# A change to a kernel

A Trainium2 kernel in raw Bass. Each change is traced through the code before it is run; then its result is given, and at the end why.

## The inputs

The reference program's inputs, by name, type and shape:

~~~text
x: float32 [3125, 64]
src: int32 [100000]
dst: int32 [100000]
edge_type_100: int32 [100000]
L0_gnn_W1: float32 [64, 64]
L0_gnn_b1: float32 [64]
L0_gnn_g1: float32 [64]
L0_gnn_be1: float32 [64]
L0_gnn_rm1: float32 [64]
L0_gnn_rv1: float32 [64]
L0_gnn_W2: float32 [64, 64]
L0_gnn_b2: float32 [64]
L0_gnn_g2: float32 [64]
L0_gnn_be2: float32 [64]
L0_gnn_rm2: float32 [64]
L0_gnn_rv2: float32 [64]
L1_gnn_W1: float32 [128, 128]
L1_gnn_b1: float32 [128]
L1_gnn_W2: float32 [128, 64]
L1_gnn_b2: float32 [64]
L2_gnn_init_rel: float32 [100, 64]
L2_gnn_c1_w_in: float32 [64, 128]
L2_gnn_c1_w_out: float32 [64, 128]
L2_gnn_c1_w_loop: float32 [64, 128]
L2_gnn_c1_w_rel: float32 [64, 128]
L2_gnn_c1_loop_rel: float32 [1, 64]
L2_gnn_c1_bias: float32 [128]
L2_gnn_c1_gamma: float32 [128]
L2_gnn_c1_beta: float32 [128]
L2_gnn_c2_w_in: float32 [128, 64]
L2_gnn_c2_w_out: float32 [128, 64]
L2_gnn_c2_w_loop: float32 [128, 64]
L2_gnn_c2_w_rel: float32 [128, 64]
L2_gnn_c2_loop_rel: float32 [1, 128]
L2_gnn_c2_bias: float32 [64]
L2_gnn_c2_gamma: float32 [64]
L2_gnn_c2_beta: float32 [64]
L3_gnn_W: float32 [64, 64]
L3_gnn_b: float32 [64]
L3_gnn_gamma: float32 [64]
L3_gnn_beta: float32 [64]
~~~

## The kernel

This version passes the check below. Parts that the changes do not touch are left out, as marked.

~~~python
from contextlib import ExitStack
import numpy as np
import concourse.bass as bass
from concourse import mybir
F32 = mybir.dt.float32
# ... lines 6 to 11 stand in the diff
P = 128
NODES = 3125
BLOCKS = 25
LO = NODES // BLOCKS
D = 64
EDGES = 100000
HALF = EDGES // 2
HP = P // 2
COLS = -(-HALF // HP)
LAST = HALF - (HP - 1) * COLS
BUCKETS = 2 * BLOCKS
TILES = HALF // P + HALF // P + BUCKETS + 2
GROUP = 4
GROUPS = TILES // GROUP
SLOTS = TILES * P
BANK = 512
BANKS = -(-NODES // BANK)
RELS = 100
# ... lines 30 to 35 stand in the diff
assert TILES % GROUP == 0 and TILES % CH == 0 and STEPS * 2 * SCATTER == COLS
assert HALF // P * 2 + 1 + BUCKETS <= TILES
def dft(d):
    n = np.arange(d)[:, None] * np.arange(d // 2)[None, :] * (2 * np.pi / d)
# ... lines 40 to 68 left out
        self.sem = ctx.enter_context(nc.semaphore(name))
        self.base = 0
class Chain:
    def __init__(self, eng, signal):
        self.eng, self.of, self.n, self.turn = eng, signal, signal.base, 0
    def __call__(self, ins):
        self.n += 1
        ins.then_inc(self.of.sem, 1)
        self.eng.wait_ge(self.of.sem, self.n + self.turn)
# ... lines 78 to 80 left out
    def close(self):
        self.of.base = self.n
def gnn_stack(nc, a, out):
    ctx = ExitStack()
    with ctx:
        used = {}
        def sb(name, shape, dt, c=ctx):
            used[name] = used.get(name, 0) + 1
            if used[name] > 1:
                name = f"{name}_{used[name]}"
            return c.enter_context(nc.sbuf_tensor(name, shape, dt))
        def signal(name):
            return Signal(ctx, nc, name)
        psum = ctx.enter_context(nc.psum_tensor("psum", [P, 8 * BANK], F32))
        load = signal("load")
        store = signal("store")
        vec = signal("vec")
        act_step = signal("act_step")
        pe_step = signal("pe_step")
        pool_step = signal("pool_step")
        passed = signal("passed")
# ... lines 102 to 107 stand in the diff
        loop_d = {d: nc.dram_tensor(f"loop_term{d}", [LO, BLOCKS * d], F32, kind="Internal").ap()
                  for d in (64, 128)}
        cst = sb("cst", [P, 3 * P + 8 + BLOCKS], F32)
        ident, before = cst[:, 0:P], cst[:, P:2 * P]
        iota = cst[:, 2 * P:3 * P]
# ... lines 113 to 115 left out
        lo_s = sb("lo_s", [P, TILES + GROUP], F32)
        gidx_s = sb("gidx_s", [P, TILES + 2 * GROUP], I32)
        bucket_r = sb("bucket_r", [1, GROUP + TILES], I16)
        deg_half = sb("deg_half", [LO, BUCKETS], F32)
        deg_in = sb("deg_in", [LO, BLOCKS], F32)
        ones_f = sb("ones_f", [P, P], F32)
# ... lines 122 to 128 stand in the diff
        rel2 = sb("rel2", [RELS, 2 * D], F32)
        sort = ExitStack()
        with sort:
            src_i = sb("src_i", [P, COLS], I32, sort)
            dst_i = sb("dst_i", [P, COLS], I32, sort)
            typ_i = sb("typ_i", [P, COLS], I32, sort)
            src_f = sb("src_f", [P, COLS], F32, sort)
            key = sb("key", [P, COLS], F32, sort)
            tmp = sb("tmp", [P, COLS], F32, sort)
            run = sb("run", [P, COLS], F32, sort)
            rank = sb("rank", [P, COLS], F32, sort)
            mask = sb("mask", [P, COLS], F32, sort)
            rec = sb("rec", [P, COLS, 4], F32, sort)
            row_i = sb("row_i", [P, COLS], I32, sort)
            cnt = sb("cnt", [P, BLOCKS], F32, sort)
            tot = sb("tot", [P, BLOCKS, 2], F32, sort)
            tot_i = sb("tot_i", [P, BLOCKS, 2], I32, sort)
            nt = sb("nt", [P, BLOCKS, 2], F32, sort)
            incl = sb("incl", [P, BLOCKS, 2], F32, sort)
# ... lines 148 to 153 stand in the diff
            with nc.Block() as block:
# ... lines 155 to 167 stand in the diff
            with nc.Block() as block:
                @block.sync
                def _(sp):
                    sp.dma_start(cst[:], a["const_small"]).then_inc(load.sem, 16)
                    n = 1
                    for t, name in ((src_i, "src"), (dst_i, "dst"), (typ_i, "edge_type_100")):
                        for h in range(2):
                            at = a[name][h * HALF:(h + 1) * HALF]
                            full = at[0:(HP - 1) * COLS].rearrange("(p c) -> p c", c=COLS)
                            rest = at[(HP - 1) * COLS:HALF].rearrange("(p c) -> p c", p=1)
                            sp.dma_start(t[h * HP:h * HP + HP - 1, :], full).then_inc(load.sem, 16)
                            sp.dma_start(t[h * HP + HP - 1:h * HP + HP, 0:LAST], rest).then_inc(load.sem, 16)
                            n += 2
                    sp.dma_start(rec_d[0:SLOTS, :].rearrange("(p t) w -> p (t w)", p=P),
                                 empty[:].rearrange("p t w -> p (t w)")).then_inc(store.sem, 16)
                    sp.wait_ge(load.sem, load.base + 16 * n)
                    sp.wait_ge(store.sem, store.base + 16)
                    load.base += 16 * n
                    store.base += 16
            with nc.Block() as block:
                @block.vector
# ... lines 189 to 201 stand in the diff
                    link(v.tensor_scalar(run[:], tmp[:], 1.0, None, ALU.mult))
                    link(v.tensor_scalar(base[:, 0:1], in_half[1], float(NODES), None, ALU.mult))
                    link(v.tensor_scalar(rec[:, :, 1], run[:], base[:, 0:1], None, ALU.add))
# ... lines 205 to 216 left out
            with nc.Block() as block:
                @block.tensor
                def _(pe):
                    nc.tensor.matmul(psum[:, 0:BLOCKS], before, cnt[:], start=True, stop=True)
                    for h in range(2):
                        last = nc.tensor.matmul(psum[:, BANK * (h + 1):BANK * (h + 1) + BLOCKS],
                                                in_half[h].to_broadcast([P, P]), cnt[:],
                                                start=True, stop=True)
                    last.then_inc(pe_step.sem, 1)
                @block.vector
                def _(dve):
                    link = Chain(dve, vec)
                    v = nc.vector
                    dve.wait_ge(pe_step.sem, pe_step.base + 1)
# ... lines 231 to 236 left out
                    link(v.tensor_copy(nt[:], tot_i[:]))
                    link(v.tensor_scalar(nt[:], nt[:], 1.0, None, ALU.max))
                    flat = nt[:].rearrange("p k h -> p (k h)")
# ... lines 240 to 245 stand in the diff
                    link(v.tensor_scalar(base[:], incl[:, :, 0], in_half[0], float(P), ALU.mult, ALU.mult))
                    link(v.tensor_scalar(base2[:], incl[:, :, 1], in_half[1], float(P), ALU.mult, ALU.mult))
                    link(v.tensor_tensor(base[:], base[:], base2[:], ALU.add))
# ... lines 249 to 271 left out
            with nc.Block() as block:
                @block.vector
                def _(dve):
                    def stage(h, first):
# ... lines 276 to 287 stand in the diff
                        for h in range(2):
                            pool.wait_ge(st_made.sem, k * 4 + 2 * h + 2)
                            pool.sem_inc(passed.sem)
                            for c in range(SCATTER):
                                nc.gpsimd.indirect_dma_start(
                                    rec_d, bass.IndirectOffsetOnAxis(ap=st_row[h][:, c:c + 1], axis=0),
                                    st_rec[h][:, c, :], None).then_inc(st_sent[h].sem, 16)
# ... lines 295 to 308 stand in the diff
                    sp.dma_start(rec_s[:].rearrange("p t w -> p (t w)"),
                                 rec_d[0:SLOTS, :].rearrange("(p t) w -> p (t w)", p=P)).then_inc(load.sem, 16)
                    sp.wait_ge(load.sem, load.base + 16)
                    load.base += 16
            with nc.Block() as block:
                @block.vector
                def _(dve):
# ... lines 316 to 318 left out
                    link(v.memset(lo_s[:], -1.0))
                    link(v.tensor_copy(lo_s[:, 0:TILES], rec_s[:, :, 0]))
                    link(v.memset(gidx_s[:], 0))
# ... lines 322 to 428 stand in the diff
        projected, evacuated = signal("projected"), signal("evacuated")
        with nc.Block() as block:
            @block.vector
            def _(dve):
# ... lines 433 to 454 stand in the diff
            with nc.Block() as block:
                @block.vector
                def _(dve):
                    link = Chain(dve, vec)
                    v = nc.vector
                    link(v.tensor_copy(parts[:, :, 0:D], h))
                    link(v.tensor_tensor(rem[:], h, parts[:, :, 0:D], ALU.subtract))
                    link(v.tensor_copy(parts[:, :, D:2 * D], rem[:]))
                    link(v.tensor_tensor(parts[:, :, 2 * D:3 * D], rem[:], parts[:, :, D:2 * D], ALU.subtract))
                    link.close()
            with nc.Block() as block:
                @block.tensor
                def _(pe):
                    with pe.Fori(0, BLOCKS // BLOCKS5) as i:
                        pe.wait_ge(agg_out.sem, i * BLOCKS5 + agg_out.base)
                        for k in range(BLOCKS5):
                            for s in range(BLOCKS):
                                mm = nc.tensor.matmul(psum[0:LO, k * BANK:k * BANK + 3 * D],
# ... lines 473 to 475 left out
                            mm.then_inc(agg_done.sem, 1)
                @block.vector
                def _(dve):
                    with dve.Fori(0, BLOCKS // BLOCKS5) as i:
                        for k in range(BLOCKS5):
                            dve.wait_ge(agg_done.sem, i * BLOCKS5 + k + 1 + agg_done.base)
                            nc.vector.tensor_reduce(
                                res[:, bass.ds(i * BLOCKS5 + k, 1), :].rearrange("p a f -> p (a f)"),
                                psum[0:LO, k * BANK:k * BANK + 3 * D].rearrange("p (c f) -> p f c", c=3),
                                AX.X, ALU.add).then_inc(agg_out.sem, 1)
                    dve.wait_ge(agg_out.sem, agg_out.base + BLOCKS)
            agg_done.base += BLOCKS
            agg_out.base += BLOCKS
        def project(ins, K, ws, res, M):
            C = len(ins)
            with ExitStack() as c:
                stage = sb("stage", [LO, C, BLOCKS5, K], F32, c)
                turn = sb("turn", [K, BLOCKS5, C * LO], F32, c)
                with nc.Block() as block:
                    @block.scalar
                    def _(act):
                        with act.Fori(0, BLOCKS // BLOCKS5) as i:
                            act.wait_ge(turned.sem, i * BLOCKS5 + turned.base)
                            for n in range(C):
                                nc.scalar.copy(stage[:, n, :, :], ins[n][:, bass.ds(i * BLOCKS5, BLOCKS5), :]).then_inc(staged.sem, 1)
                            for k in range(BLOCKS5):
                                act.wait_ge(turned.sem, i * BLOCKS5 + k + 1 + turned.base)
                                act.wait_ge(projected.sem, i * BLOCKS5 + projected.base)
                                nc.scalar.copy(turn[:, k, :], psum[0:K, k * BANK:k * BANK + C * LO]).then_inc(copied.sem, 1)
                    @block.tensor
                    def _(pe):
                        with pe.Fori(0, BLOCKS // BLOCKS5) as i:
                            pe.wait_ge(staged.sem, i * C + C + staged.base)
                            pe.wait_ge(copied.sem, i * BLOCKS5 + copied.base)
                            pe.sem_inc(passed.sem)
                            for k in range(BLOCKS5):
                                for n in range(C):
                                    mm = nc.tensor.transpose(psum[0:K, k * BANK + n * LO:k * BANK + (n + 1) * LO],
                                                             stage[:, n, k, :], ident[0:LO, 0:LO])
                                mm.then_inc(turned.sem, 1)
                            pe.wait_ge(evacuated.sem, i + evacuated.base)
                            for k in range(BLOCKS5):
                                pe.wait_ge(copied.sem, i * BLOCKS5 + k + 1 + copied.base)
                                for n in range(C):
                                    mm = nc.tensor.matmul(psum[0:LO, 5 * BANK + k * P:5 * BANK + k * P + M],
# ... lines 521 to 524 left out
                    def _(dve):
                        with dve.Fori(0, BLOCKS // BLOCKS5) as i:
                            dve.wait_ge(projected.sem, i * BLOCKS5 + BLOCKS5 + projected.base)
                            nc.vector.tensor_copy(
                                res[:, bass.ds(i * BLOCKS5, BLOCKS5), :],
                                psum[0:LO, 5 * BANK:5 * BANK + BLOCKS5 * P].rearrange("p (k m) -> p k m", m=P)[:, :, 0:M],
                            ).then_inc(evacuated.sem, 1)
                        dve.wait_ge(evacuated.sem, evacuated.base + BLOCKS // BLOCKS5)
# ... lines 533 to 544 left out
                def _(dve):
                    link = Chain(dve, vec)
                    steps(nc.vector, link)
                    link.close()
# ... lines 549 to 551 left out
                def _(act):
                    link = Chain(act, act_step)
                    link(step())
                    link.close()
# ... lines 556 to 558 left out
                def _(sp):
                    for dst, src in pairs:
                        sp.dma_start(dst, src).then_inc(load.sem, 16)
                    sp.wait_ge(load.sem, load.base + 16 * len(pairs))
            load.base += 16 * len(pairs)
        def store_all(pairs):
            with nc.Block() as block:
                @block.sync
                def _(sp):
                    for dst, src in pairs:
                        sp.dma_start(dst, src).then_inc(store.sem, 16)
                    sp.wait_ge(store.sem, store.base + 16 * len(pairs))
# ... lines 571 to 593 left out
        def batch_norm(y, m, gamma, beta):
            with ExitStack() as c:
# ... lines 596 to 598 left out
                def total(src, finish):
                    vector_steps(lambda v, link: link(v.tensor_reduce(part_sum[:], src.rearrange("p b m -> p m b"), AX.X, ALU.add)))
                    with nc.Block() as block:
                        @block.tensor
                        def _(pe):
                            nc.tensor.matmul(psum[0:LO, 0:m], ones_f[0:LO, 0:LO], part_sum[:],
                                             start=True, stop=True).then_inc(pe_step.sem, 1)
                        @block.vector
                        def _(dve):
                            dve.wait_ge(pe_step.sem, pe_step.base + 1)
                            link = Chain(dve, vec)
                            finish(nc.vector, link)
                            link.close()
# ... lines 612 to 619 left out
                def scale(v, link):
                    link(v.tensor_tensor(stat[:], stat[:], gamma, ALU.mult))
                    link(v.tensor_tensor(y, y, over_nodes(stat[:], m), ALU.mult))
# ... lines 623 to 629 stand in the diff
            w = sb("l0_w", [D, 2, D], F32, c)
            load_all([(vs[:, i, :], row(f"L0_gnn_{n}", D)) for i, n in enumerate(vectors)]
                     + [(w[:, i, :], a[f"L0_gnn_W{i + 1}"]) for i in range(2)])
            at = {n: vs[:, i, :] for i, n in enumerate(vectors)}
# ... lines 634 to 692 left out
        RING = 4
# ... lines 694 to 699 left out
        def edge_pass(d, acc, rel_parts):
            W = 3 * d // 2
            RS = 2 * d
# ... lines 703 to 864 left out
                def _(pe):
                    for j, (to, lhs, rhs, turned_) in enumerate(jobs):
                        k, m = to.shape
                        where = psum[0:k, j * BANK:j * BANK + m]
                        mm = nc.tensor.transpose(where, lhs, rhs) if turned_ else \
                            nc.tensor.matmul(where, lhs, rhs, start=True, stop=True)
                        mm.then_inc(pe_step.sem, 1)
                @block.vector
                def _(dve):
                    link = Chain(dve, vec)
                    for j, (to, *_) in enumerate(jobs):
                        k, m = to.shape
                        dve.wait_ge(pe_step.sem, pe_step.base + j + 1)
                        link(nc.vector.tensor_copy(to, psum[0:k, j * BANK:j * BANK + m]))
                    link.close()
            pe_step.base += len(jobs)
        load_all([(rel[:], a["L2_gnn_init_rel"])])
        def comp_layer(c, n, d, m, feats, rel_in, res, rel_next):
            W = 3 * d // 2
# ... lines 884 to 1008 left out
~~~

## The check

Each version is built for the chip and then run in the instruction-level simulator with its race detector on. The run must end, and the outputs must be finite and agree with the reference within bounds. A version can fail by a data race, a semaphore race, a deadlock, NaN or inf, wrong values, a read of memory that it has not written, or a refusal by the build. The simulator fills memory that was never written with NaN and refuses most reads of bytes that still belong to an earlier tile.

## Change 1, to the kernel above

~~~diff
--- before.py
+++ after.py
@@ -6,6 +6,7 @@
 BF16 = mybir.dt.bfloat16
 I32 = mybir.dt.int32
 I16 = mybir.dt.int16
+U16 = mybir.dt.uint16
 ALU = mybir.AluOpType
 ACT = mybir.ActivationFunctionType
 AX = mybir.AxisListType
@@ -30,6 +31,9 @@
 CH = 104
 NCH = TILES // CH
 EPS = 1e-5
+QUAD = 4
+VR = 3
+SHIFT = 8
 SCATTER = 23
 STEPS = COLS // (2 * SCATTER)
 BLOCKS5 = 5
@@ -102,6 +106,8 @@
         rec_d = nc.dram_tensor("sorted_edges", [SLOTS + P, 4], F32, kind="Internal").ap()
         typ_d = nc.dram_tensor("sorted_types", [TILES + 2 * GROUP, P], BF16, kind="Internal").ap()
         adj_d = nc.dram_tensor("adj_saved", [LO, BLOCKS * NODES], BF16, kind="Internal").ap()
+        quads_d = nc.dram_tensor("fours", [1, (TILES + QUAD) * 4], U16, kind="Internal").ap()
+        bank_d = nc.dram_tensor("tile_banks", [2, TILES], F32, kind="Internal").ap()
         x_d = nc.dram_tensor("x_saved", [LO, BLOCKS * D], F32, kind="Internal").ap()
         table_d = {d: nc.dram_tensor(f"gather_table{d}", [2 * NODES, d], F32, kind="Internal").ap()
                    for d in (64, 128)}
@@ -122,7 +128,10 @@
         one_col = cst[:, 3 * P + 3:3 * P + 4]
         ones_b = sb("ones_b", [P, 1], BF16)
         first_tile_i = sb("first_tile_i", [1, BUCKETS + 2], I32)
-        x = sb("x", [LO, BLOCKS, D], F32)
+        first_tile_f = sb("first_tile_f", [P, BLOCKS], F32)
+        start_col = sb("start_col", [P, 1], F32)
+        x_room = sb("x", [P, max(BLOCKS * D, 2 * (TILES + QUAD))], F32)
+        x = x_room[0:LO, 0:BLOCKS * D].rearrange("p (s d) -> p s d", s=BLOCKS)
         dinv = sb("dinv", [LO, BLOCKS], F32)
         dinv_half = sb("dinv_half", [LO, BLOCKS, 2], F32)
         rel = sb("rel", [RELS, D], F32)
@@ -148,6 +157,14 @@
             base = sb("base", [P, BLOCKS], F32, sort)
             base2 = sb("base2", [P, BLOCKS], F32, sort)
             empty = sb("empty", [P, TILES, 4], F32, sort)
+            dst_lo = sb("dst_lo", [P, COLS], F32, sort)
+            dst_block = sb("dst_block", [P, COLS], F32, sort)
+            zero_b = sb("zero_b", [P, P], BF16, sort)
+            oh_slo = [sb(f"oh_slo{h}", [P, SCATTER, LO], BF16, sort) for h in range(2)]
+            oh_sbk = [sb(f"oh_sbk{h}", [P, SCATTER, BUCKETS], BF16, sort) for h in range(2)]
+            oh_dlo = [sb(f"oh_dlo{h}", [P, SCATTER, LO], BF16, sort) for h in range(2)]
+            oh_dbk = [sb(f"oh_dbk{h}", [P, SCATTER, BLOCKS], BF16, sort) for h in range(2)]
+            deg_made, deg_used = signal("deg_made"), signal("deg_used")
             st_rec = [sb(f"st_rec{h}", [P, SCATTER, 4], F32, sort) for h in range(2)]
             st_row = [sb(f"st_row{h}", [P, SCATTER], I32, sort) for h in range(2)]
             st_made, st_sent = signal("staged"), [signal(f"sent{h}") for h in range(2)]
@@ -155,13 +172,14 @@
                 @block.vector
                 def _(dve):
                     link = Chain(dve, vec)
-                    for t, v in ((src_i, -1), (dst_i, 0), (typ_i, 0)):
+                    for t, v in ((src_i, -1), (dst_i, -1), (typ_i, 0)):
                         link(nc.vector.memset(t[:], v))
                     link(nc.vector.memset(empty[:, :, 0], -1.0))
                     link(nc.vector.memset(empty[:, :, 1], 0.0))
                     link(nc.vector.memset(empty[:, :, 2], float(P - 1)))
                     link(nc.vector.memset(empty[:, :, 3], 0.0))
                     link(nc.vector.memset(rank[:], 0.0))
+                    link(nc.vector.memset(zero_b[:], 0.0))
                     link(nc.vector.memset(ones_f[:], 1.0))
                     link(nc.vector.memset(ones_b[:], 1.0))
                     link.close()
@@ -189,13 +207,17 @@
                 def _(dve):
                     link = Chain(dve, vec)
                     v = nc.vector
+                    def divide(n, lo, block):
+                        link(v.tensor_scalar(row_i[:], n, 1.0 / BLOCKS, 0.02, ALU.mult, ALU.add))
+                        link(v.tensor_copy(tmp[:], row_i[:]))
+                        link(v.scalar_tensor_tensor(key[:], tmp[:], -float(BLOCKS), n, ALU.mult, ALU.add))
+                        link(v.tensor_scalar(mask[:], key[:], 0.0, None, ALU.is_lt))
+                        link(v.tensor_tensor(lo, tmp[:], mask[:], ALU.subtract))
+                        link(v.scalar_tensor_tensor(block, mask[:], float(BLOCKS), key[:], ALU.mult, ALU.add))
+                    link(v.tensor_copy(src_f[:], dst_i[:]))
+                    divide(src_f[:], dst_lo[:], dst_block[:])
                     link(v.tensor_copy(src_f[:], src_i[:]))
-                    link(v.tensor_scalar(row_i[:], src_f[:], 1.0 / BLOCKS, 0.02, ALU.mult, ALU.add))
-                    link(v.tensor_copy(tmp[:], row_i[:]))
-                    link(v.scalar_tensor_tensor(key[:], tmp[:], -float(BLOCKS), src_f[:], ALU.mult, ALU.add))
-                    link(v.tensor_scalar(mask[:], key[:], 0.0, None, ALU.is_lt))
-                    link(v.tensor_tensor(rec[:, :, 0], tmp[:], mask[:], ALU.subtract))
-                    link(v.scalar_tensor_tensor(run[:], mask[:], float(BLOCKS), key[:], ALU.mult, ALU.add))
+                    divide(src_f[:], rec[:, :, 0], run[:])
                     link(v.tensor_scalar(mask[:], src_f[:], 0.0, None, ALU.is_lt))
                     link(v.scalar_tensor_tensor(key[:], mask[:], 100.0, run[:], ALU.mult, ALU.add))
                     link(v.tensor_copy(tmp[:], dst_i[:]))
@@ -240,6 +262,7 @@
                     link(v.tensor_tensor_scan(incl[:].rearrange("p k h -> p (k h)"), flat, flat,
                                               0.0, ALU.add, ALU.bypass))
                     link(v.tensor_tensor(incl[:], incl[:], nt[:], ALU.subtract))
+                    link(v.tensor_copy(first_tile_f[:], incl[:, :, 0]))
                     link(v.memset(first_tile_i[:], TILES))
                     link(v.tensor_copy(first_tile_i[:, 0:BUCKETS],
                                        incl[0:1].rearrange("p k h -> p (k h)")))
@@ -276,12 +299,44 @@
                         at = bass.ds(first + h * SCATTER, SCATTER)
                         nc.vector.tensor_copy(st_row[h][:], row_i[:, at]).then_inc(st_made.sem, 1)
                         nc.vector.tensor_copy(st_rec[h][:], rec[:, at, :]).then_inc(st_made.sem, 1)
+                    def one_hots(h, first, n):
+                        dve.wait_ge(deg_used.sem, n)
+                        at = bass.ds(first + h * SCATTER, SCATTER)
+                        for to, of, size in ((oh_slo, rec[:, at, 0:1], LO), (oh_sbk, rec[:, at, 3:4], BUCKETS),
+                                             (oh_dlo, dst_lo[:, at].rearrange("p (g a) -> p g a", a=1), LO),
+                                             (oh_dbk, dst_block[:, at].rearrange("p (g a) -> p g a", a=1), BLOCKS)):
+                            ins = nc.vector.tensor_tensor(
+                                to[h][:], iota[:, 0:size].rearrange("p (a l) -> p a l", a=1).to_broadcast([P, SCATTER, size]),
+                                of.to_broadcast([P, SCATTER, size]), ALU.is_equal)
+                        ins.then_inc(deg_made.sem, 1)
+                    dve.sem_inc(deg_used.sem, 2)
                     for h in range(2):
                         stage(h, 0)
+                    for h in range(2):
+                        one_hots(h, 0, h + 1)
                     with dve.Fori(1, STEPS) as k:
                         for h in range(2):
                             dve.wait_ge(st_sent[h].sem, k * (16 * SCATTER))
                             stage(h, k * (2 * SCATTER))
+                            one_hots(h, k * (2 * SCATTER), k * 2 + (h + 1))
+                    dve.wait_ge(deg_used.sem, 2 * STEPS + 2)
+                    nc.vector.tensor_copy(deg_half[:], psum[0:LO, 0:BUCKETS]).then_inc(deg_made.sem, 1)
+                    nc.vector.tensor_copy(deg_in[:], psum[0:LO, BANK:BANK + BLOCKS]).then_inc(deg_made.sem, 1)
+                    dve.wait_ge(deg_made.sem, 2 * STEPS + 2)
+                @block.tensor
+                def _(pe):
+                    for bank, size in ((0, BUCKETS), (1, BLOCKS)):
+                        nc.tensor.matmul(psum[0:LO, bank * BANK:bank * BANK + size], zero_b[:, 0:LO], zero_b[:, 0:size],
+                                         start=True, stop=False, skip_group_check=True)
+                    with pe.Fori(0, STEPS) as k:
+                        for h in range(2):
+                            pe.wait_ge(deg_made.sem, k * 2 + (h + 1))
+                            for c in range(SCATTER):
+                                nc.tensor.matmul(psum[0:LO, 0:BUCKETS], oh_slo[h][:, c, :], oh_sbk[h][:, c, :],
+                                                 start=False, stop=False, skip_group_check=True)
+                                mm = nc.tensor.matmul(psum[0:LO, BANK:BANK + BLOCKS], oh_dlo[h][:, c, :], oh_dbk[h][:, c, :],
+                                                      start=False, stop=False, skip_group_check=True)
+                            mm.then_inc(deg_used.sem, 1)
                 @block.gpsimd
                 def _(pool):
                     with pool.Fori(0, STEPS) as k:
@@ -295,14 +350,17 @@
                     for h in range(2):
                         pool.wait_ge(st_sent[h].sem, 16 * SCATTER * STEPS)
         adj_stack = ExitStack()
-        adj_t = sb("adj", [LO, BLOCKS * NODES], BF16, adj_stack)
-        table = ExitStack()
-        dst_s = sb("dst_s", [P, TILES], F32, table)
+        ROW = TILES + QUAD
+        dst_s = x_room[:, 0:ROW]
+        key_s = x_room[:, ROW:2 * ROW]
         with ExitStack() as t1:
             rec_s = sb("rec_s", [P, TILES, 4], F32, t1)
             m1 = sb("m1", [P, TILES], F32, t1)
+            m2 = sb("m2", [P, TILES], F32, t1)
             typ_t = sb("typ_t", [CH, NCH, P], BF16, t1)
             none_b = sb("none_b", [2 * GROUP, P], BF16, t1)
+            lohi = sb("lohi", [CH, 2, NCH], F32, t1)
+            lohi_i = sb("lohi_i", [CH, 2, NCH], I32, t1)
             with nc.Block() as block:
                 @block.sync
                 def _(sp):
@@ -322,107 +380,233 @@
                     link(v.tensor_copy(gidx_s[:, 0:TILES], rec_s[:, :, 1]))
                     link(v.memset(bucket_r[:], 0))
                     link(v.tensor_copy(bucket_r[:, GROUP:], rec_s[0:1, :, 3]))
-                    link(v.tensor_scalar(m1[:], rec_s[:, :, 1], float(NODES), -float(NODES), ALU.is_ge, ALU.mult))
-                    link(v.tensor_tensor(dst_s[:], rec_s[:, :, 1], m1[:], ALU.add))
+                    link(v.tensor_scalar(m1[:], rec_s[:, :, 1], float(NODES), None, ALU.is_ge))
+                    link(v.memset(dst_s[:], -1.0))
+                    link(v.scalar_tensor_tensor(dst_s[:, 0:TILES], m1[:], -float(NODES), rec_s[:, :, 1], ALU.mult, ALU.add))
+                    link(v.tensor_tensor(m1[:], rec_s[:, :, 3], m1[:], ALU.subtract))
+                    link(v.memset(key_s[:], -1.0))
+                    link(v.scalar_tensor_tensor(key_s[:, 0:TILES], m1[:], LO / 2.0, lo_s[:, 0:TILES], ALU.mult, ALU.add))
+                    link(v.tensor_scalar(m1[:], lo_s[:, 0:TILES], 0.0, None, ALU.is_lt))
+                    link(v.scalar_tensor_tensor(m2[:], m1[:], -9999.0, dst_s[:, 0:TILES], ALU.mult, ALU.add))
+                    link(v.scalar_tensor_tensor(m1[:], m1[:], 9999.0, dst_s[:, 0:TILES], ALU.mult, ALU.add))
+                    link(v.tensor_tensor(first_tile_f[:], first_tile_f[:], ident[:, 0:BLOCKS], ALU.mult))
+                    link(v.tensor_reduce(start_col[:], first_tile_f[:], AX.X, ALU.add))
                     link.close()
             with nc.Block() as block:
                 @block.tensor
                 def _(pe):
                     for c in range(NCH):
-                        nc.tensor.transpose(psum[0:CH, c * BANK:c * BANK + P], rec_s[:, c * CH:(c + 1) * CH, 2],
-                                            ident).then_inc(pe_step.sem, 1)
-                @block.vector
-                def _(dve):
+                        if c > 1:
+                            pe.wait_ge(vec.sem, vec.base + 3 * (c - 1))
+                        for i, of in enumerate((rec_s[:, c * CH:(c + 1) * CH, 2], m1[:, c * CH:(c + 1) * CH],
+                                                m2[:, c * CH:(c + 1) * CH])):
+                            nc.tensor.transpose(psum[0:CH, (3 * (c % 2) + i) * BANK:(3 * (c % 2) + i) * BANK + P], of,
+                                                ident).then_inc(pe_step.sem, 1)
+                @block.vector
+                def _(dve):
+                    v = nc.vector
                     for c in range(NCH):
-                        dve.wait_ge(pe_step.sem, pe_step.base + c + 1)
-                        nc.vector.tensor_copy(typ_t[:, c, :], psum[0:CH, c * BANK:c * BANK + P]).then_inc(vec.sem, 1)
+                        at = [psum[0:CH, (3 * (c % 2) + i) * BANK:(3 * (c % 2) + i) * BANK + P] for i in range(3)]
+                        dve.wait_ge(pe_step.sem, pe_step.base + 3 * c + 3)
+                        v.tensor_copy(typ_t[:, c, :], at[0]).then_inc(vec.sem, 1)
+                        v.tensor_reduce(lohi[:, 0, c:c + 1], at[1], AX.X, ALU.min).then_inc(vec.sem, 1)
+                        v.tensor_reduce(lohi[:, 1, c:c + 1], at[2], AX.X, ALU.max).then_inc(vec.sem, 1)
+                    vec.base += 3 * NCH
+                    dve.wait_ge(vec.sem, vec.base)
+                    link = Chain(dve, vec)
+                    link(v.tensor_scalar(lohi[:, 1, :], lohi[:, 1, :], 0.0, None, ALU.max))
+                    link(v.tensor_tensor(lohi[:, 0, :], lohi[:, 0, :], lohi[:, 1, :], ALU.min))
+                    link(v.tensor_copy(lohi_i[:], lohi[:]))
+                    link(v.tensor_scalar(lohi_i[:], lohi_i[:], 9, None, ALU.arith_shift_right))
+                    link(v.tensor_copy(lohi[:], lohi_i[:]))
+                    link.close()
                 @block.sync
                 def _(sp):
-                    sp.wait_ge(vec.sem, vec.base + NCH)
+                    sp.wait_ge(vec.sem, vec.base)
                     sp.dma_start(typ_d[0:TILES, :].rearrange("(c t) p -> t c p", t=CH),
                                  typ_t[:]).then_inc(store.sem, 16)
                     sp.dma_start(typ_d[TILES:TILES + 2 * GROUP, :], none_b[:]).then_inc(store.sem, 16)
-                    sp.wait_ge(store.sem, store.base + 32)
-            pe_step.base += NCH
-            vec.base += NCH
-            store.base += 32
-        RING = 2
-        with table:
-            with ExitStack() as t2:
-                iota16 = sb("iota16", [P, NODES], I16, t2)
-                oh_dst = sb("oh_dst", [P, RING * NODES], BF16, t2)
-                oh_src = sb("oh_src", [P, RING * P], BF16, t2)
-                zeros = sb("zeros", [P, BANK], BF16, t2)
-                tile_made, tile_done, banks_free = signal("tile_made"), signal("tile_done"), signal("banks_free")
-                with nc.Block() as block:
-                    @block.gpsimd
-                    def _(pool):
-                        nc.gpsimd.iota(iota16[:], pattern=[[1, NODES]], base=0,
-                                       channel_multiplier=0).then_inc(pool_step.sem, 1)
-                        pool.wait_ge(pool_step.sem, pool_step.base + 1)
-                    @block.vector
-                    def _(dve):
-                        link = Chain(dve, vec)
-                        link(nc.vector.memset(zeros[:], 0.0))
-                        link.close()
-                pool_step.base += 1
-                with nc.Block() as block:
-                    @block.vector
-                    def _(dve):
-                        with dve.Fori(0, TILES // RING) as i:
-                            for u in range(RING):
-                                dve.wait_ge(tile_done.sem, i * RING + u + 1)
-                                nc.vector.tensor_scalar(oh_src[:, u * P:u * P + LO], iota16[:, 0:LO],
-                                                        lo_s[:, bass.ds(i * RING + u, 1)], None, ALU.is_equal)
-                                nc.vector.tensor_scalar(oh_dst[:, u * NODES:(u + 1) * NODES], iota16[:],
-                                                        dst_s[:, bass.ds(i * RING + u, 1)], None,
-                                                        ALU.is_equal).then_inc(tile_made.sem, 1)
-                    @block.tensor
-                    def _(pe):
-                        pe.sem_inc(tile_done.sem, RING)
-                        nc.tensor.matmul(psum[0:LO, 7 * BANK:8 * BANK], zeros[:, 0:LO], zeros[:],
-                                         start=True, stop=False, skip_group_check=True)
-                        with pe.Fori(0, BLOCKS) as b:
-                            for bank in range(BANKS):
-                                pe.wait_ge(banks_free.sem, b * BANKS + bank + 1)
-                                nc.tensor.matmul(psum[0:LO, bank * BANK:(bank + 1) * BANK], zeros[:, 0:LO], zeros[:],
-                                                 start=True, stop=False, skip_group_check=True)
-                            for h in range(2):
-                                t0 = pe.value_load(first_tile_i[0:1, bass.ds(b * 2 + h, 1)], min_val=0, max_val=TILES)
-                                t1_ = pe.value_load(first_tile_i[0:1, bass.ds(b * 2 + h + 1, 1)], min_val=0, max_val=TILES)
-                                with pe.Fori(t0, t1_) as t:
-                                    pe.wait_ge(tile_made.sem, t + 1)
-                                    lhs = oh_src[:, bass.ds((t % RING) * P, LO)]
-                                    for bank in range(BANKS):
-                                        w = min(BANK, NODES - bank * BANK)
-                                        nc.tensor.matmul(psum[0:LO, bank * BANK:bank * BANK + w], lhs,
-                                                         oh_dst[:, bass.ds((t % RING) * NODES + bank * BANK, w)],
-                                                         start=False, stop=False, skip_group_check=True)
-                                    nc.tensor.matmul(psum[0:LO, bass.ds(b * 2 + (7 * BANK + h), 1)], lhs, ones_b[:],
-                                                     start=False, stop=False,
-                                                     skip_group_check=True).then_inc(tile_done.sem, 1)
-                    @block.scalar
-                    def _(act):
-                        act.sem_inc(banks_free.sem, BANKS)
-                        with act.Fori(0, BLOCKS) as b:
-                            t1_ = act.value_load(first_tile_i[0:1, bass.ds(b * 2 + 2, 1)], min_val=0, max_val=TILES)
-                            act.wait_ge(tile_done.sem, t1_ + RING)
-                            for bank in range(BANKS):
-                                w = min(BANK, NODES - bank * BANK)
-                                nc.scalar.copy(adj_t[:, bass.ds(b * NODES + bank * BANK, w)],
-                                               psum[0:LO, bank * BANK:bank * BANK + w]).then_inc(banks_free.sem, 1)
-                        act.wait_ge(banks_free.sem, BANKS * (BLOCKS + 1))
-                        nc.scalar.copy(deg_half[:], psum[0:LO, 7 * BANK:7 * BANK + BUCKETS]).then_inc(act_step.sem, 1)
-                        act.wait_ge(act_step.sem, act_step.base + 1)
-                    @block.sync
-                    def _(sp):
-                        with sp.Fori(0, BLOCKS) as b:
-                            sp.wait_ge(banks_free.sem, b * BANKS + 2 * BANKS)
-                            sp.dma_start(adj_d[:, bass.ds(b * NODES, NODES)],
-                                         adj_t[:, bass.ds(b * NODES, NODES)]).then_inc(store.sem, 16)
-                        sp.wait_ge(store.sem, store.base + 16 * BLOCKS)
-                act_step.base += 1
-                store.base += 16 * BLOCKS
+                    for i in range(2):
+                        sp.dma_start(bank_d[i, :].rearrange("(c t) -> t c", t=CH),
+                                     lohi[:, i, :], allow_slow_non_contiguous=True).then_inc(store.sem, 16)
+                    sp.wait_ge(store.sem, store.base + 64)
+                    store.base += 64
+            pe_step.base += 3 * NCH
+        with ExitStack() as t1:
+            def row_of(name, dt=F32):
+                return sb(name, [1, ROW], dt, t1)
+            quads = sb("quads", [1, ROW, 4], U16, t1)
+            tiles_i = sb("tiles_i", [P, TILES], I32, t1)
+            starts = sb("starts", [P, TILES], F32, t1)
+            first, last, same, nth, nth_i, blocked, lead, q_first, q_end, t_a = (
+                row_of(n, I32 if n == "nth_i" else F32) for n in
+                ("first", "last", "same", "nth", "nth_i", "blocked", "lead", "q_first", "q_end", "t_a"))
+            with nc.Block() as block:
+                @block.gpsimd
+                def _(pool):
+                    nc.gpsimd.iota(tiles_i[:], pattern=[[1, TILES]], base=0,
+                                   channel_multiplier=0).then_inc(pool_step.sem, 1)
+                @block.sync
+                def _(sp):
+                    sp.wait_ge(vec.sem, vec.base + 2)
+                    for i, to in enumerate((first, last)):
+                        sp.dma_start(to[:, 0:TILES], bank_d[i:i + 1, :]).then_inc(load.sem, 16)
+                @block.tensor
+                def _(pe):
+                    pe.wait_ge(vec.sem, vec.base + 4)
+                    for i, (a0, a1) in enumerate(((0, BANK), (BANK, TILES))):
+                        nc.tensor.matmul(psum[0:1, a0:a1], ones_f[0:BLOCKS, 0:1], starts[0:BLOCKS, a0:a1],
+                                         start=True, stop=True).then_inc(pe_step.sem, 1)
+                @block.vector
+                def _(dve):
+                    link = Chain(dve, vec)
+                    v = nc.vector
+                    link(v.memset(first[:], 99.0))
+                    link(v.memset(last[:], -99.0))
+                    link(v.memset(same[:], 0.0))
+                    dve.wait_ge(pool_step.sem, pool_step.base + 1)
+                    link(v.tensor_scalar(starts[:], tiles_i[:], start_col[:], None, ALU.is_equal))
+                    dve.wait_ge(pe_step.sem, pe_step.base + 2)
+                    link(v.tensor_scalar(same[:, 0:TILES], psum[0:1, 0:TILES], -1.0, 1.0, ALU.mult, ALU.add))
+                    link(v.tensor_tensor_scan(nth[:], same[:], same[:], 0.0, ALU.mult, ALU.add))
+                    link(v.tensor_copy(nth_i[:], nth[:]))
+                    link(v.tensor_scalar(nth_i[:], nth_i[:], QUAD - 1, None, ALU.bitwise_and))
+                    link(v.tensor_scalar(lead[:], nth_i[:], 0.0, None, ALU.is_equal))
+                    link(v.memset(lead[:, TILES:], 0.0))
+                    dve.wait_ge(load.sem, load.base + 32)
+                    link(v.tensor_copy(q_first[:], first[:]))
+                    link(v.tensor_copy(q_end[:], last[:]))
+                    for k in range(1, QUAD):
+                        n = ROW - k
+                        link(v.tensor_scalar(blocked[:, 0:n], nth[:, k:], float(k), 99.0, ALU.is_lt, ALU.mult))
+                        link(v.tensor_tensor(t_a[:, 0:n], first[:, k:], blocked[:, 0:n], ALU.add))
+                        link(v.tensor_tensor(q_first[:, 0:n], q_first[:, 0:n], t_a[:, 0:n], ALU.min))
+                        link(v.tensor_tensor(t_a[:, 0:n], last[:, k:], blocked[:, 0:n], ALU.subtract))
+                        link(v.tensor_tensor(q_end[:, 0:n], q_end[:, 0:n], t_a[:, 0:n], ALU.max))
+                    link(v.tensor_scalar(q_first[:], q_first[:], float(BANKS - 1), None, ALU.min))
+                    link(v.tensor_scalar(q_end[:], q_end[:], 0.0, 1.0, ALU.max, ALU.add))
+                    link(v.tensor_copy(quads[:, :, 0], q_first[:]))
+                    link(v.tensor_copy(quads[:, :, 1], q_end[:]))
+                    link(v.tensor_tensor(t_a[:], q_end[:], q_first[:], ALU.subtract))
+                    link(v.tensor_tensor(t_a[:], t_a[:], lead[:], ALU.mult))
+                    link(v.tensor_tensor_scan(nth[:], t_a[:], t_a[:], 0.0, ALU.add, ALU.bypass))
+                    link(v.tensor_tensor(nth[:], nth[:], t_a[:], ALU.subtract))
+                    link(v.tensor_tensor(nth[:], nth[:], q_first[:], ALU.subtract))
+                    link(v.tensor_scalar(quads[:, :, 2], nth[:], float(SHIFT), None, ALU.add))
+                    link(v.tensor_tensor_scan(nth[:], lead[:], lead[:], 0.0, ALU.add, ALU.bypass))
+                    link(v.tensor_tensor(quads[:, :, 3], nth[:], lead[:], ALU.subtract))
+                    link.close()
+            pool_step.base += 1
+            load.base += 32
+            pe_step.base += 2
+            with nc.Block() as block:
+                @block.sync
+                def _(sp):
+                    sp.dma_start(quads_d, quads[:].rearrange("p t w -> p (t w)")).then_inc(store.sem, 16)
+                    sp.wait_ge(store.sem, store.base + 16)
+            store.base += 16
+        adj_t = sb("adj", [LO, BLOCKS * NODES], BF16, adj_stack)
+        with ExitStack() as t2:
+            quads = sb("quads", [1, ROW, 4], U16, t2)
+            iota16 = sb("iota16", [P, BANKS * BANK], I16, t2)
+            oh_dst = sb("oh_dst", [P, VR * QUAD * BANK], BF16, t2)
+            oh_src = sb("oh_src", [P, VR * QUAD * P], BF16, t2)
+            zeros = sb("zeros", [P, BANK], BF16, t2)
+            src_made, dst_made, dst_used = signal("src_made"), signal("dst_made"), signal("dst_used")
+            banks_free = signal("banks_free")
+            with nc.Block() as block:
+                @block.gpsimd
+                def _(pool):
+                    nc.gpsimd.iota(iota16[:], pattern=[[1, BANKS * BANK]], base=0,
+                                   channel_multiplier=0).then_inc(pool_step.sem, 1)
+                    pool.wait_ge(pool_step.sem, pool_step.base + 1)
+                @block.vector
+                def _(dve):
+                    link = Chain(dve, vec)
+                    link(nc.vector.memset(zeros[:], 0.0))
+                    link.close()
+                @block.sync
+                def _(sp):
+                    sp.dma_start(quads[:].rearrange("p t w -> p (t w)"), quads_d).then_inc(load.sem, 16)
+                    sp.wait_ge(load.sem, load.base + 16)
+            pool_step.base += 1
+            load.base += 16
+            def block_tiles(eng, b):
+                return [eng.value_load(first_tile_i[0:1, bass.ds(b * 2 + e, 1)], min_val=0, max_val=TILES)
+                        for e in (0, 2)]
+            def four(eng, regs, t):
+                eng.load(regs, quads[0:1, bass.ds(t, 1), :].rearrange("p a w -> p (a w)"))
+                return [eng.snap(r, min_val=lo, max_val=hi) for r, lo, hi in
+                        zip(regs, (0, 1, 0, 0), (BANKS - 1, BANKS, BANKS * TILES, TILES))]
+            with nc.Block() as block:
+                @block.vector
+                def _(dve):
+                    regs = [dve.alloc_register(f"four_v{i}") for i in range(4)]
+                    with dve.Fori(0, BLOCKS) as b:
+                        t0, t1_ = block_tiles(dve, b)
+                        with dve.Fori(t0, t1_, QUAD) as t:
+                            first_bank, end_bank, visits, number = four(dve, regs, t)
+                            dve.wait_ge(dst_used.sem, visits + first_bank + 1)
+                            for k in range(QUAD):
+                                ins = nc.vector.tensor_scalar(
+                                    oh_src[:, bass.ds((number % VR) * (QUAD * P) + k * P, LO)],
+                                    iota16[:, bass.ds(b * LO, LO)], key_s[:, bass.ds(t + k, 1)], None, ALU.is_equal)
+                            ins.then_inc(src_made.sem, 1)
+                            with dve.Fori(first_bank, end_bank) as bank:
+                                v = dve.snap(visits + bank, min_val=0, max_val=BANKS * TILES)
+                                dve.wait_ge(dst_used.sem, v + 1)
+                                for k in range(QUAD):
+                                    ins = nc.vector.tensor_scalar(
+                                        oh_dst[:, bass.ds((v % VR) * (QUAD * BANK) + k * BANK, BANK)],
+                                        iota16[:, bass.ds(bank * BANK, BANK)], dst_s[:, bass.ds(t + k, 1)],
+                                        None, ALU.is_equal)
+                                ins.then_inc(dst_made.sem, 1)
+                @block.tensor
+                def _(pe):
+                    regs = [pe.alloc_register(f"four_p{i}") for i in range(4)]
+                    pe.sem_inc(dst_made.sem, SHIFT)
+                    pe.sem_inc(dst_used.sem, SHIFT + VR)
+                    with pe.Fori(0, BLOCKS) as b:
+                        t0, t1_ = block_tiles(pe, b)
+                        for bank in range(BANKS):
+                            pe.wait_ge(banks_free.sem, b * BANKS + bank + 1)
+                            nc.tensor.matmul(psum[0:LO, bank * BANK:(bank + 1) * BANK], zeros[:, 0:LO], zeros[:],
+                                             start=True, stop=False, skip_group_check=True)
+                        with pe.Fori(t0, t1_, QUAD) as t:
+                            first_bank, end_bank, visits, number = four(pe, regs, t)
+                            pe.wait_ge(src_made.sem, number + 1)
+                            pe.sem_inc(passed.sem)
+                            with pe.Fori(first_bank, end_bank) as bank:
+                                v = pe.snap(visits + bank, min_val=0, max_val=BANKS * TILES)
+                                pe.wait_ge(dst_made.sem, v + 1)
+                                for k in range(QUAD):
+                                    mm = nc.tensor.matmul(
+                                        psum[0:LO, bass.ds(bank * BANK, BANK)],
+                                        oh_src[:, bass.ds((number % VR) * (QUAD * P) + k * P, LO)],
+                                        oh_dst[:, bass.ds((v % VR) * (QUAD * BANK) + k * BANK, BANK)],
+                                        start=False, stop=False, skip_group_check=True)
+                                mm.then_inc(dst_used.sem, 1)
+                @block.scalar
+                def _(act):
+                    act.sem_inc(banks_free.sem, BANKS)
+                    regs = [act.alloc_register(f"four_a{i}") for i in range(4)]
+                    with act.Fori(0, BLOCKS) as b:
+                        t1_ = act.value_load(first_tile_i[0:1, bass.ds(b * 2 + 2, 1)], min_val=0, max_val=TILES)
+                        first_bank, _, visits, _ = four(act, regs, t1_)
+                        act.wait_ge(dst_used.sem, visits + first_bank + VR)
+                        for bank in range(BANKS):
+                            w = min(BANK, NODES - bank * BANK)
+                            nc.scalar.copy(adj_t[:, bass.ds(b * NODES + bank * BANK, w)],
+                                           psum[0:LO, bank * BANK:bank * BANK + w]).then_inc(banks_free.sem, 1)
+                    act.wait_ge(banks_free.sem, BANKS * (BLOCKS + 1))
+                @block.sync
+                def _(sp):
+                    with sp.Fori(0, BLOCKS) as b:
+                        sp.wait_ge(banks_free.sem, b * BANKS + 2 * BANKS)
+                        sp.dma_start(adj_d[:, bass.ds(b * NODES, NODES)],
+                                     adj_t[:, bass.ds(b * NODES, NODES)]).then_inc(store.sem, 16)
+                    sp.wait_ge(store.sem, store.base + 16 * BLOCKS)
+            store.base += 16 * BLOCKS
         adj = adj_t[:].rearrange("p (s l h) -> p s h l", s=BLOCKS, h=BLOCKS)
         agg_done, agg_out = signal("agg_done"), signal("agg_out")
         staged, turned, copied = signal("dense_staged"), signal("turned"), signal("copied")
@@ -433,22 +617,6 @@
                 for s in (agg_out, turned, copied, projected, evacuated):
                     dve.sem_inc(s.sem)
                     s.base = 1
-        def degrees_in():
-            with nc.Block() as block:
-                @block.tensor
-                def _(pe):
-                    with pe.Fori(0, BLOCKS) as d:
-                        for s in range(BLOCKS):
-                            mm = nc.tensor.matmul(psum[0:LO, bass.ds(d, 1)], adj[:, s, bass.ds(d, 1), :].rearrange("p a l -> p (a l)"),
-                                                  ones_b[0:LO, :], start=(s == 0), stop=(s == BLOCKS - 1))
-                        mm.then_inc(agg_done.sem, 1)
-                @block.vector
-                def _(dve):
-                    dve.wait_ge(agg_done.sem, agg_done.base + BLOCKS)
-                    link = Chain(dve, vec)
-                    link(nc.vector.tensor_copy(deg_in[:], psum[0:LO, 0:BLOCKS]))
-                    link.close()
-            agg_done.base += BLOCKS
         def aggregate(c, h, res):
             parts = sb("agg_parts", [LO, BLOCKS, 3 * D], BF16, c)
             rem = sb("agg_rem", [LO, BLOCKS, D], F32, c)
@@ -623,7 +791,6 @@
                     link(v.tensor_tensor(y, y, over_nodes(beta, m), ALU.add))
                 vector_steps(scale)
         load_all([(x[:].rearrange("p b f -> p (b f)"), a["x"].rearrange("(p b) f -> p (b f)", b=BLOCKS))])
-        degrees_in()
         with ExitStack() as c:
             vectors = ["b1", "g1", "be1", "rm1", "rv1", "b2", "g2", "be2", "rm2", "rv2"]
             vs = sb("l0_vectors", [LO, len(vectors), D], F32, c)
~~~

### Trace

1. Hunks in order.
- Constants `U16`, `QUAD = 4`, `VR = 3`, `SHIFT = 8`; DRAM `quads_d`, `bank_d` [2, TILES].
- `x` becomes a view of `x_room`, which also holds `dst_s` and `key_s`; new `first_tile_f`, `start_col`.
- Sort scope: `dst_lo`, `dst_block`, `zero_b`, eight one-hot buffers, signals `deg_made`, `deg_used`; `dst_i` pad becomes -1; `divide` runs twice.
- Scatter block: `one_hots` on VectorE, degree matmuls into banks 0 and 1, copies to `deg_half`, `deg_in`.
- Transpose block: three transposes per chunk, banks 0-5, `lohi`, four stores on SP; the `vec` and `store` base updates move inside the engine functions.
- New quad table block; adjacency block rewritten with `src_made`, `dst_made`, `dst_used`.
- `degrees_in` removed.

2. Numbers. COLS = 782, STEPS = 782/46 = 17, TILES = 390+390+50+2 = 832, NCH = 8, BANKS = 7, ROW = 836. `x_room` width is max(1600, 1672) = 1672. The `x` load comes after the adjacency block, the last reader of `key_s` and `dst_s`.

3. Sort-scope space per partition: ten [P, COLS] 4-byte tiles plus two new ones, 37.5 KB; `rec` 12.5 KB; `empty` 13.3 KB; one-hots 2×23×(125+50+125+25)×2 = 29.9 KB. Far below 208 KiB. In scope t2, `adj_t` 156250 B + `iota16` 7168 + `oh_dst` 12288 + `oh_src` 3072 + `quads` 6688 + `zeros` 1024 = 186.5 KB. Outer tiles add roughly 19 KB (`x_room` 6688, `lo_s` 3344, `gidx_s` 3360, `cst` 1668, `bucket_r` 1672, small ones). Removed were `oh_dst` 12500, `iota16` 6250 and `dst_s` 3328; growth is about 8.5 KB. The estimate is about 205 KB against 213 KB.

4. Degree block. `deg_used` starts at 2. `one_hots(h, 0, h+1)` waits 1, 2: met. Trip k=1, h=0 waits 3, reached only when PE's last matmul of (0,0) completes, which frees buffer 0. Trip 16, h=1 waits 34 = 2 + 32, after (15,1). Final wait 36 = 2+34, all matmuls done. PE waits `deg_made` k·2+h+1; only the last of four `tensor_tensor`s increments it, resting on VectorE's in-order queue. `rec[:, :, 3]` is written in left-out lines. Pad edges with dst -1: `row_i` = -0.02 → 0, key -1, lo = -1, which matches no iota value. Banks 0 and 1 are zeroed by `start=True` matmuls on `zero_b`, written in an earlier block. This block closes.

5. Transpose block, PE against DVE. PE is traced first, with `vec.base` = V. Chunk c=2 waits V+3, the three reads of chunk 0's banks 0-2; c=7 waits V+18, chunk 5's banks 3-5. DVE waits `pe_step` 3c+3. Bank reuse is ordered. In the DVE function `vec.base += 3 * NCH` gives V+24, and `link.close()` sets V+29. SP is written last, so `sp.wait_ge(vec.sem, vec.base)` is V+29, after the final `tensor_copy(lohi[:], lohi_i[:])`, provided functions are traced in written order. `none_b` is written in left-out lines. `bank_d` view "(c t) -> t c" is [104, 8], matching `lohi[:, i, :]`; `store.base + 64` counts four DMAs.

6. Quad table block, with `vec.base` = W at trace of SP and PE. The DVE chain gives `memset(first)` W+1, `memset(last)` W+2, `memset(same)` W+3, `starts` W+4. SP waits W+2 before loading `first[:, 0:TILES]` and `last`; PE waits W+4. DVE waits `pe_step.base + 2` before reading `psum[0:1, 0:832]`, one VectorE read across banks 0 and 1, and `load.base + 32` for both DMAs. `start_col` is a [P,1] pointer: partition b < 25 holds the start of block b; partitions ≥ 25 hold 0 but the matmul reads `starts[0:BLOCKS]` only. Every bucket has `nt` ≥ 1, so starts are distinct. The Pool `iota` has no own wait, but DVE waits on it.

7. The scan. `tensor_tensor_scan(nth, same, same, 0.0, mult, add)` is meant as state·same + same: 0 at a start, counting up otherwise. The Trainium skill does not give the operand order; with both inputs `same` and commutative ops either order agrees. `lead[:, TILES:]` is zeroed. `tensor_scalar(lead, nth_i, 0.0, is_equal)` and the `bitwise_and` on I32 to I32 have matching types where bits matter.

8. What the last block covers. `first_tile_i` is filled with TILES, then entries 0..49 overwritten. Block 24 runs from entry 48 to entry 50 = 832, including empty tiles. Empty tiles: lo -1, `m1` = 9999, `m2` = -9999; max with 0 gives 0, min gives 0, so first = last = 0: one visit of bank 0 with `key_s` = -1, matching nothing. Tail reads t+k ≤ 834 < 836, memset to -1.

9. Keys. `rec[3]` minus the half bit is 2b; times 62.5 plus lo gives 125b+lo, compared with `iota16[b*125 ...]`. A quad crossing into block b+1 gets keys outside the window, giving zero rows. For an empty slot `rec[3]` = 0 and lo -1 give -1. `iota16` max index 24·125+124 < 3584.

10. Visit counting. Let S be visits before a quad; `visits` = S − q_first + 8, positive since q_first ≤ 6. v = visits + bank starts at S+8. `dst_made` starts at 8, PE waits v+1: first visit needs 9, one production. `dst_used` starts at 11; DVE waits v+1: visits v = 8, 9, 10 pass, v = 11 needs 12, visit 8 consumed, and slot 11%3 = 8%3 = 2. For `oh_src`, the wait S+9 means 11 + done ≥ S+9, done ≥ S−2. Quad n overwrites quad n−3's slot; quads n−1 and n−2 each have at least one visit (q_first ≤ first[t] ≤ last[t] < q_end), so n−3's visits lie within S−2. Tight but closed. v ≤ 7·~233+8, under 5824.

11. ACT waits `visits + first_bank + VR` = S+11 at tile `t1_`, so all S visits before the next block are done. At `t1_` = 832: first = 99 clamps to 6, `lead` is 0, the scan holds the total T, visits = T − 6 + 8, wait T+11, the final value. Every block has a visit, so the zeroing matmuls precede it in PE order. PE waits `banks_free` b·7+bank+1: for b=1, bank 0 needs 8, ACT's first copy. Bank 6 matmuls span 512 columns; iota ≥ 3125 never equals a dst. SP waits 7b+14, block b copied.

12. Neighbours and removals. `pe.wait_ge(src_made…)` is separated from the next wait by `sem_inc(passed)`. On DVE the four `oh_src` writes touch disjoint columns. `degrees_in` took `agg_done` and `vec` waits, whose bases stay consistent. `deg_in` now counts by dst lo × block, the same layout as before.

13. Weighing. No printed line gives a certain fault. Residual risks: register pressure from nested `Fori` with four-register loads and `snap`s, the SBUF margin of step 3, and the detector's view of the several initial `sem_inc`s. The riskiest new access is the `oh_src` overwrite, closed by `dve.wait_ge(dst_used.sem, visits + first_bank + 1)` together with at least one visit per quad. The forecast is a pass, with a build refusal as the likeliest alternative.

Verdict before the run: it passes the check (chance of passing: 57 in 100).

### Result

The version passed the check.

## Why change 1 passed

A near version read memory that it had not written, or went out of bounds:

~~~text
RuntimeError: Attempt to read data for sbuf tensor start_col (id: 62) accessed memory that's potentially conflicting with
  - same (line 94, 
~~~

From that version to this one:

~~~diff
--- before.py
+++ after.py
@@ -7,4 +7,5 @@
 I32 = mybir.dt.int32
 I16 = mybir.dt.int16
+U16 = mybir.dt.uint16
 ALU = mybir.AluOpType
 ACT = mybir.ActivationFunctionType
@@ -106,5 +107,5 @@
         typ_d = nc.dram_tensor("sorted_types", [TILES + 2 * GROUP, P], BF16, kind="Internal").ap()
         adj_d = nc.dram_tensor("adj_saved", [LO, BLOCKS * NODES], BF16, kind="Internal").ap()
-        quads_d = nc.dram_tensor("fours", [1, (TILES + QUAD) * 4], I16, kind="Internal").ap()
+        quads_d = nc.dram_tensor("fours", [1, (TILES + QUAD) * 4], U16, kind="Internal").ap()
         bank_d = nc.dram_tensor("tile_banks", [2, TILES], F32, kind="Internal").ap()
         x_d = nc.dram_tensor("x_saved", [LO, BLOCKS * D], F32, kind="Internal").ap()
@@ -129,4 +130,5 @@
         first_tile_i = sb("first_tile_i", [1, BUCKETS + 2], I32)
         first_tile_f = sb("first_tile_f", [P, BLOCKS], F32)
+        start_col = sb("start_col", [P, 1], F32)
         x_room = sb("x", [P, max(BLOCKS * D, 2 * (TILES + QUAD))], F32)
         x = x_room[0:LO, 0:BLOCKS * D].rearrange("p (s d) -> p s d", s=BLOCKS)
@@ -360,5 +362,4 @@
             lohi = sb("lohi", [CH, 2, NCH], F32, t1)
             lohi_i = sb("lohi_i", [CH, 2, NCH], I32, t1)
-            start_col = sb("start_col", [P, 1], F32, t1)
             with nc.Block() as block:
                 @block.sync
@@ -435,5 +436,5 @@
             def row_of(name, dt=F32):
                 return sb(name, [1, ROW], dt, t1)
-            quads = sb("quads", [1, ROW, 4], I16, t1)
+            quads = sb("quads", [1, ROW, 4], U16, t1)
             tiles_i = sb("tiles_i", [P, TILES], I32, t1)
             starts = sb("starts", [P, TILES], F32, t1)
@@ -507,5 +508,5 @@
         adj_t = sb("adj", [LO, BLOCKS * NODES], BF16, adj_stack)
         with ExitStack() as t2:
-            quads = sb("quads", [1, ROW, 4], I16, t2)
+            quads = sb("quads", [1, ROW, 4], U16, t2)
             iota16 = sb("iota16", [P, BANKS * BANK], I16, t2)
             oh_dst = sb("oh_dst", [P, VR * QUAD * BANK], BF16, t2)
~~~

The most fragile spot is the lifetime of `start_col`. It is written inside the first `with ExitStack() as t1:` scope, by `link(v.tensor_reduce(start_col[:], first_tile_f[:], AX.X, ALU.add))`. It is read inside the second `with ExitStack() as t1:` scope, by `link(v.tensor_scalar(starts[:], tiles_i[:], start_col[:], None, ALU.is_equal))`. Between the two, the first scope closes and frees its tiles.

The line that keeps this right is `start_col = sb("start_col", [P, 1], F32)`. It takes the default `c=ctx`, so the bytes stay reserved across both scopes.

The near version had `start_col = sb("start_col", [P, 1], F32, t1)`. Its bytes were freed and handed to the second scope's rows. The message names the pair: a read of `start_col` "potentially conflicting with" `same`. The chain runs `link(v.memset(same[:], 0.0))` just before the read of `start_col`. On a chip, the overlapping word of partition 0 would likely be overwritten (not run).

The rule comes from the code and the message: a tile read after its `ExitStack` closes may share bytes with a later tile. The simulator pass settles nothing about the chip.

The trace in hindsight. No step tested the lifetime of `start_col`: step 6 checked its contents only, never that it outlives the first `t1` scope. Steps 5, 6, 10 and 11 closed the semaphore risks correctly.

Step 3: the count of ten [P, COLS] 4-byte tiles holds; with the two new ones, 12×3128 = 37536 B. Its "growth is about 8.5 KB" is too high. `zeros` existed before, and the old `oh_src` (512 B) was also removed. New bytes are 7168 + 12288 + 3072 + 6688 + 288 (`x_room` over `x`) + 104 (`first_tile_f`, `start_col`) = 29608, removed bytes are 12500 + 6250 + 3328 + 512 = 22590, so the growth is about 7.0 KB.

Step 8 is right that empty tiles give bank 0. `empty[:, :, 1]` is 0.0 and the half term comes first, so `dst_s` is 0 and the step holds.

The pass settles the SBUF margin, register pressure and initial `sem_inc` doubts. Steps 4 and 5 rested on left-out lines; steps 5 and 7 guessed trace order and scan order.

To carry over. When a change splits work into two `ExitStack` scopes, check for each tile written in the first and read in the second that its `sb(...)` call names an outer context, not the scope that closes between write and read.
